# A change to a kernel

A Trainium2 kernel in Tile for eight cores. Each change is traced through the code before it is run; then its result is given, and at the end why.

## The inputs

From the reference program:

~~~python
kernel_name = 'mk_adj_resnorm_d2_adj_256_572df4'
def setup_float32(seed: int = 0):
    np.random.seed(seed)
    _w = jnp.asarray
    def _rec_inputs():
        import jax
        import jax.numpy as jnp
        _gk = jax.random.key(0)
        x = -0.0002928 + 1 * jax.random.normal(jax.random.fold_in(_gk, 1), (16, 1024, 256), jnp.float32)
        _a = jax.random.bernoulli(jax.random.fold_in(_gk, 2), 0.015625, (1024, 1024))
        _a = jnp.logical_or(_a, jnp.swapaxes(_a, -1, -2))
        _a = jnp.logical_or(_a, jnp.eye(1024, dtype=bool))
        _af = _a.astype(jnp.float32)
        _af = _af * jax.random.uniform(jax.random.fold_in(_gk, 3), (1024, 1024), jnp.float32, 0.05, 5.06092)
        adj = _af
        return x, adj
    x, adj = _rec_inputs()
    def _L0_gnn_setup():
        import jax, jax.numpy as jnp
        import numpy as np
        HEADS = 4
        key = jax.random.key(0)
        k1, k2, k3 = jax.random.split(key, 3)
        B, N, C = (16, 1024, 256)
        x = jax.random.normal(k1, (B, N, C), dtype=jnp.float32)
        para = jnp.ones((1, C, 32, 32), dtype=jnp.float32)
        adj = jax.random.normal(k2, (N, N), dtype=jnp.float32)
        kv_w = jax.random.normal(k3, (C, 2 * C), dtype=jnp.float32) * 0.02
        return {'x': x, 'para': para, 'adj': adj, 'kv_w': kv_w}
    _L0_gnn_all = _L0_gnn_setup()
    _L0_gnn_in = {k: v for k, v in _L0_gnn_all.items() if k in ('para', 'kv_w', )}
    del _L0_gnn_all
    def _L1_gnn_setup():
        import jax, jax.numpy as jnp
        import numpy as np
        N = 6890
        B = 32
        IN_DIM = 256
        HID_DIM = 128
        def _make_adj(key):
            a = jax.random.uniform(key, (N, N), dtype=jnp.float32)
            a = (a < 0.001).astype(jnp.float32)
            a = jnp.maximum(a, a.T)
            deg = jnp.sum(a, axis=1, keepdims=True)
            return a / jnp.maximum(deg, 1.0)
        def _graph_conv(x, adj, w_loop, w_neigh, b):
            loop = jnp.einsum('bnd,dh->bnh', x, w_loop)
            neigh = jnp.einsum('nm,bmh->bnh', adj, jnp.einsum('bnd,dh->bnh', x, w_neigh))
            return loop + neigh + b
        key = jax.random.key(0)
        k = jax.random.split(key, 8)
        s1 = 1.0 / np.sqrt(IN_DIM)
        s2 = 1.0 / np.sqrt(HID_DIM)
        return {'x': jax.random.normal(k[0], (B, N, IN_DIM), dtype=jnp.float32), 'adj': _make_adj(k[1]), 'w1_loop': jax.random.normal(k[2], (IN_DIM, HID_DIM), dtype=jnp.float32) * s1, 'w1_neigh': jax.random.normal(k[3], (IN_DIM, HID_DIM), dtype=jnp.float32) * s1, 'b1': jnp.zeros((HID_DIM,), dtype=jnp.float32), 'w2_loop': jax.random.normal(k[4], (HID_DIM, IN_DIM), dtype=jnp.float32) * s2, 'w2_neigh': jax.random.normal(k[5], (HID_DIM, IN_DIM), dtype=jnp.float32) * s2, 'b2': jnp.zeros((IN_DIM,), dtype=jnp.float32)}
    _L1_gnn_all = _L1_gnn_setup()
    _L1_gnn_in = {k: v for k, v in _L1_gnn_all.items() if k in ('w1_loop', 'w1_neigh', 'b1', 'w2_loop', 'w2_neigh', 'b2', )}
    del _L1_gnn_all
    return {
        "x": x,
        "adj": adj,
        "L0_gnn_para": _L0_gnn_in["para"],
        "L0_gnn_kv_w": _L0_gnn_in["kv_w"],
        "L1_gnn_w1_loop": _L1_gnn_in["w1_loop"],
        "L1_gnn_w1_neigh": _L1_gnn_in["w1_neigh"],
        "L1_gnn_b1": _L1_gnn_in["b1"],
        "L1_gnn_w2_loop": _L1_gnn_in["w2_loop"],
        "L1_gnn_w2_neigh": _L1_gnn_in["w2_neigh"],
        "L1_gnn_b2": _L1_gnn_in["b2"],
    }
def setup_inputs():
    return {k: jnp.asarray(v).astype(jnp.bfloat16) for k, v in setup_float32(0).items()}
~~~

## The kernel

This version passes the check below. Parts that the changes do not touch are left out, as marked.

~~~python
import concourse.bass as bass
import concourse.tile as tile
from concourse import mybir
from concourse.libnrt import (
    PhysicalAddress,
    get_dma_mask_from_physical,
    logical_to_physical_core_id,
)
from concourse.masks import make_identity
_N_CORES = 8
F32 = mybir.dt.float32
BF16 = mybir.dt.bfloat16
# ... lines 13 to 15 left out
NB = 2
N = 1024
C = 256
REC_LO = 1e-30
REC_HI = 1e26
def input_shard_spec():
    return {"x": (("core_a", "core_b", "hbm"), None, None)}
class Background:
    def __init__(self):
        self.gens = []
        self.ready = {}
        self.t = 0.0
        self.hold = None
    def push(self, gen, first=False):
        self.gens.insert(0 if first else len(self.gens), gen)
        self.ready[id(gen)] = self.t
    def _advance(self, gen):
        try:
# ... lines 34 to 44 stand in the diff
            gen = self.hold or next((g for g in self.gens if self.ready[id(g)] <= self.t), None)
            if gen is None:
                return
            self._advance(gen)
    def finish(self, gen):
        while gen in self.gens:
            ready = [g for g in self.gens if self.ready[id(g)] <= self.t]
            if self.hold:
                self._advance(self.hold)
            elif gen in ready:
                self._advance(gen)
            elif ready:
                self._advance(ready[0])
            else:
# ... lines 59 to 65 stand in the diff
                self._advance(gen)
def kernel(tc: tile.TileContext, ins: dict, outs: list) -> None:
    nc = tc.nc
    x, adj = ins["x"], ins["adj"]
    out = outs[0]
    kscale = (1.0 + 1e-06) / (8.0 + 1e-06)
    from contextlib import ExitStack
    with ExitStack() as ctx:
        const = ctx.enter_context(tc.sbuf_pool(name="const", bufs=1))
        keep = ctx.enter_context(tc.sbuf_pool(name="keep", bufs=1))
        psum = ctx.enter_context(tc.psum_pool(name="psum", bufs=3))
        ctx.enter_context(tc.manual_schedule(engines={mybir.EngineType.PE}))
        bg = Background()
        pid = nc.sync.partition_id()
        nc.scalar.preload_act_table(ACT.Exp)
        xT = [keep.tile([128, 2, N], BF16, name=f"xT{b}") for b in range(NB)]
        x_nat = [keep.tile([128, 8, C], BF16, name=f"xn{b}") for b in range(NB)]
        adj_n = keep.tile([128, 8, N], BF16, name="adj_n")
        adjT = keep.tile([128, 8, N], BF16, name="adjT")
        para = const.tile([128, 2, N], BF16, name="para")
        kvw = const.tile([128, 2, 2 * C], BF16, name="kvw")
        w1n = const.tile([128, 2, 128], BF16, name="w1n")
        w1l = const.tile([128, 2, 128], BF16, name="w1l")
        w2n = const.tile([128, C], BF16, name="w2n")
        w2l = const.tile([128, C], BF16, name="w2l")
        b1b = const.tile([128, 1], BF16, name="b1b")
        b1 = const.tile([128, 1], F32, name="b1")
        b2p = const.tile([128, C], BF16, name="b2p")
        ones = const.tile([128, 128], BF16, name="ones")
        ident = const.tile([128, 128], BF16, name="ident")
        mhalf = const.tile([128, 8], F32, name="mhalf")
# ... lines 97 to 101 left out
        nc.sync.dma_start(out=x_nat[0][:], in_=x[0].rearrange("(t p) c -> p t c", p=128))
# ... lines 103 to 106 left out
        nc.sync.dma_start(out=x_nat[1][:], in_=x[1].rearrange("(t p) c -> p t c", p=128))
        nc.vector.memset(ones[:], 1.0)
        nc.gpsimd.memset(mhalf[:], -0.5)
        make_identity(nc, ident[:])
        nc.sync.dma_start(out=w1n[:], in_=ins["L1_gnn_w1_neigh"][:, :].rearrange("(k p) m -> p k m", p=128))
# ... lines 112 to 114 left out
        nc.sync.dma_start(out=b1b[:], in_=ins["L1_gnn_b1"][:].unsqueeze(1))
# ... lines 116 to 119 left out
        c_bc = [keep.tile([128, 512 if b == 0 else N], F32, name=f"cbc{b}") for b in range(NB)]
# ... lines 121 to 124 left out
        recs = [keep.tile([128, 8, 4], F32, name=f"recs{b}") for b in range(NB)]
# ... lines 126 to 130 left out
        l1 = ctx.enter_context(tc.sbuf_pool(name="l1", bufs=1))
        stage = nc.dram_tensor("stage", [8, NB, N * C], BF16)
        def wtile(shape, dt=F32):
            return psum.tile(shape, dt, tag="w", name="w", bufs=2)
        def stile(shape):
            return psum.tile(shape, F32, tag="s", name="s")
        def evac(eng, out, in_):
            if eng == "a":
                nc.scalar.activation(out=out, in_=in_, func=ACT.Copy)
            else:
                nc.vector.tensor_copy(out=out, in_=in_)
        cps = {}
        def nb_part(b):
            w2 = wtile([128, 8])
            for t in range(8):
                for k in range(2):
                    nc.tensor.matmul(w2[:, t:t + 1], lhsT=xT[b][:, k, t * 128:(t + 1) * 128], rhs=ones[:, 0:1],
                                     start=(k == 0), stop=(k == 1))
            nc.vector.tensor_scalar(out=nbias[b][:], in0=w2[:], scalar1=-1.0 / 512.0, scalar2=None, op0=ALU.mult)
        def c_part(b, h, w):
            for k in range(2):
                nc.tensor.matmul(w, lhsT=ones[:], rhs=xT[b][:, k, h * 512:(h + 1) * 512], start=(k == 0), stop=(k == 1))
# ... lines 153 to 164 left out
        def v_part(b, t, w):
            for k in range(2):
                nc.tensor.matmul(w, lhsT=xT[b][:, k, t * 128:(t + 1) * 128], rhs=kvw[:, k, C:2 * C],
                                 start=(k == 0), stop=(k == 1))
        def v_evac(b, t0, t1_, w, eng):
            evac(eng, vA[b][:, t0:t1_, :, 0:64], w.rearrange("p t (h d) -> p t h d", h=4))
# ... lines 171 to 177 left out
        def vproj(b):
            for g in range(4):
                w = wtile([128, 2, C])
                for j in range(2):
                    v_part(b, g * 2 + j, w[:, j, :])
                v_evac(b, g * 2, g * 2 + 2, w[:], "v")
                yield "pe", 525
        wg = {}
        def wg_unit(b, h, u, sub_eng):
            th = ph.tile([128, 2, 512], F16, name="th", bufs=3)
            if h is None:
                nc.scalar.activation(out=th[:].rearrange("p a m -> p (a m)"), in_=c_bc[b][:], func=ACT.Tanh,
                                     bias=nbias[b][:, u:u + 1], scale=1.0 / 512.0)
                aj = adj_n[:, u, :].rearrange("p (a m) -> p a m", a=2)
            else:
                src = cps[b][:, 0:512] if h == 0 else c_bc[b][:]
                for j in range(2):
                    nc.scalar.activation(out=th[:, j, :], in_=src, func=ACT.Tanh,
                                         bias=nbias[b][:, 2 * u + j:2 * u + j + 1], scale=1.0 / 512.0)
# ... lines 197 to 235 left out
        flags = set()
        def after(f0, f1, gen):
            while f0 not in flags or f1 not in flags:
                yield "gap", 300
            yield from gen
        pre = {}
        Pt = {}
        sched = {"act": 0.0, "done": []}
        def act(ns):
            sched["act"] = max(sched["act"], bg.t) + ns
        def step(b, h, pr, mt):
            s = stile([128, 2, 512])
            for i in range(2):
                nc.tensor.matmul(s[:, i, :], lhsT=kT[b][i * 64:(i + 1) * 64, pr, mt * 128:(mt + 1) * 128],
                                 rhs=qT[b][i * 64:(i + 1) * 64, pr, h * 512:(h + 1) * 512], start=True, stop=True)
            p = pp.tile([128, 2, 512], BF16, name="p")
            nc.scalar.activation(out=p[:], in_=s[:], func=ACT.Exp, scale=float(kscale))
            Pt[b, h, pr, mt] = p
            if len(sched["done"]) >= 3:
                bg.t = max(bg.t, sched["done"][-3])
            bg.t += 263 if mt % 2 == 0 else 480
            sched["act"] = max(sched["act"], bg.t + 150) + 904
            sched["done"].append(sched["act"])
        def pre_tile(b, h):
            if (b, h) not in pre:
                pre[b, h] = l1.tile([128, 4, C], BF16, name="pre", bufs=2)
            return pre[b, h]
        def pv_norm(b, h, pr, i, w, j0, j1):
            rec = recs[b][:, (h * 2 + pr) * 2 + i, j0:j1]
            nc.vector.reciprocal(out=rec, in_=w[:, j0:j1, 64])
            c0 = pr * 128 + i * 64
            nc.vector.tensor_tensor(out=pre_tile(b, h)[:, j0:j1, c0:c0 + 64], in0=w[:, j0:j1, 0:64],
                                    in1=rec.unsqueeze(2).to_broadcast([128, j1 - j0, 64]), op=ALU.mult)
        def pv(b, h, pr):
            yield "gap", 1300
            ps = [Pt.pop((b, h, pr, mt)) for mt in range(8)]
            for i in range(2):
                w = wtile([128, 4, 65])
                for j in range(4):
                    for mt in range(8):
                        nc.tensor.matmul(w[:, j, :], lhsT=ps[mt][:, i, j * 128:(j + 1) * 128],
                                         rhs=vA[b][:, mt, pr * 2 + i, :], start=(mt == 0), stop=(mt == 7))
                    yield "hold", 290
                pv_norm(b, h, pr, i, w, 0, 4)
            flags.add(("pv", b, h, pr))
        def ln_stats(src, j0, j1, eps, mv, rs):
            n = j1 - j0
            st = l1.tile([128, 4, 6], F32, name="st", bufs=4)
            ve = l1.tile([128, 4], F32, name="ve", bufs=4)
            for j in range(n):
                nc.vector.bn_stats(out=st[:, j, :], in_=src[:, j, :])
            for j in range(n):
                nc.vector.bn_aggr(out=mv[:, j0 + j, :], in_=st[:, j, :])
            nc.vector.tensor_scalar(out=ve[:, 0:n], in0=mv[:, j0:j1, 1], scalar1=float(eps), scalar2=None, op0=ALU.add)
            nc.gpsimd.tensor_tensor(out=rs[:, j0:j1], in0=ve[:, 0:n], in1=mhalf[:, 0:n], op=ALU.pow)
        y3 = {}
        t1 = {}
        yT = {}
        hT = {}
        uT = {}
        def l1_tiles(b):
            if b not in yT:
                yT[b] = l1.tile([128, 2, N], BF16, name="yT", bufs=2)
                t1[b] = l1.tile([128, 8, 128], BF16, name="t1", bufs=2)
                hT[b] = l1.tile([128, N], BF16, name="h1T", bufs=2)
# ... lines 301 to 357 stand in the diff
            for mt in range(4):
                nc.tensor.matmul(w, lhsT=t1[b][:, mt, :], rhs=adjT[:, mt, h * 512:(h + 1) * 512],
                                 start=(mt == 0), stop=False)
                yield "hold", 263
            if h == 0:
                for k in range(2):
                    nc.tensor.matmul(w, lhsT=w1l[:, k, :], rhs=yT[b][:, k, 0:512], start=False, stop=False)
                yield "hold", 525
        def h1_b(b, h, w):
            if h == 1:
                for k in range(2):
                    nc.tensor.matmul(w, lhsT=w1l[:, k, :], rhs=yT[b][:, k, 512:1024], start=False, stop=False)
                yield "hold", 525
            for mt in range(4, 8):
                nc.tensor.matmul(w, lhsT=t1[b][:, mt, :], rhs=adjT[:, mt, h * 512:(h + 1) * 512],
                                 start=False, stop=(mt == 7))
                yield "hold", 263
        def h1_relu(b, h, w, eng):
            sl = slice(h * 512, (h + 1) * 512)
            if eng == "a":
                nc.scalar.activation(out=hT[b][:, sl], in_=w, func=ACT.Relu, bias=b1[:, 0:1])
# ... lines 379 to 395 stand in the diff
                yield "hold", 263
            evac(eng, uT[b][:, h * 512:(h + 1) * 512], w[:])
        def l1_mid(b):
            for h in range(2):
                w = wtile([128, 512])
                yield from h1_a(b, h, w[:])
                yield from h1_b(b, h, w[:])
                h1_relu(b, h, w[:], "v")
            yield "gap", 1300
            for h in range(2):
                yield from h1_tr(b, h, "v")
            yield "gap", 1300
            for h in range(2):
                yield from u_part(b, h, "v")
        zt = {}
        def z_pre(b, t, w):
            nc.tensor.matmul(w, lhsT=ones[:], rhs=b2p[:].unsqueeze(1).to_broadcast([128, 2, C]), start=True, stop=False)
            for j in range(2):
                nc.tensor.matmul(w[:, j, :], lhsT=hT[b][:, (t + j) * 128:(t + j + 1) * 128], rhs=w2l[:], start=False, stop=False)
        def l1_back(b, t, w, tail=False):
            for j in range(2):
                nc.tensor.matmul(w[:, j, :], lhsT=uT[b][:, (t + j) * 128:(t + j + 1) * 128], rhs=w2n[:], start=False,
                                 stop=(j == 1))
            r = l1.tile([128, 2, C], F32, name="r", bufs=3)
            nc.vector.scalar_tensor_tensor(out=r[:], in0=w, scalar=0.0, in1=y3[b, t // 4][:, t % 4:t % 4 + 2, :],
                                           op0=ALU.max, op1=ALU.add)
            mv = l1.tile([128, 2, 2], F32, name="mvb", bufs=4)
            rs = l1.tile([128, 2], F32, name="rsb", bufs=4)
            ln_stats(r[:], 0, 2, 4e-5, mv, rs)
            o = l1.tile([128, 2, C], BF16, name="o", bufs=4)
            if tail:
                nm = l1.tile([128, 2], F32, name="nm", bufs=4)
                nc.vector.scalar_tensor_tensor(out=nm[:], in0=mv[:, :, 0], scalar=-1.0, in1=rs[:], op0=ALU.mult, op1=ALU.mult)
            for j in range(2):
                if tail:
                    nc.scalar.activation(out=o[:, j, :], in_=r[:, j, :], func=ACT.Identity, scale=rs[:, j:j + 1],
                                         bias=nm[:, j:j + 1])
                else:
                    nc.vector.tensor_scalar(out=o[:, j, :], in0=r[:, j, :], scalar1=mv[:, j, 0:1], scalar2=rs[:, j:j + 1],
# ... lines 435 to 457 stand in the diff
            k_ = kT[b][:].rearrange("p a n -> p (a n)")
# ... lines 459 to 464 stand in the diff
                    fk = l1.tile([128, N], BF16, name="fk", bufs=1)
                    fv = l1.tile([128, 8, 130], BF16, name="fv", bufs=1)
                    nc.vector.tensor_copy(out=fq[:], in_=q_[:, bass.ds(pr * N + j * 128 + h * 512, 128)])
# ... lines 468 to 474 stand in the diff
                                             rhs=fk[i * 64:(i + 1) * 64, hh * 512:(hh + 1) * 512],
                                             start=True, stop=True)
                        mx = l1.tile([128, 1], F32, name="fmx", bufs=1)
                        nc.vector.tensor_reduce(out=mx[:], in_=s[:], op=ALU.max, axis=mybir.AxisListType.X)
                        nc.vector.tensor_scalar(out=mx[:], in0=mx[:], scalar1=-float(kscale), scalar2=None, op0=ALU.mult)
                        scr = l1.tile([128, 2 * N], BF16, name="scr", bufs=1)
                        fe, ft = scr[:, 0:N], scr[:, N:2 * N].rearrange("p (t c) -> p t c", t=8)
                        den = l1.tile([128, 1], F32, name="fden", bufs=1)
# ... lines 483 to 497 stand in the diff
        def l1_rest(b):
            yield from l1_mid(b)
            for t in range(0, 8, 2):
                w = wtile([128, 2, C])
                z_pre(b, t, w[:])
                yield "hold", 525
                l1_back(b, t, w[:])
                yield "pe", 263
        cc = ctx.enter_context(tc.collective(replica_groups=[list(range(8))], shared_outs=[stage[:]], sems=8))
        state = {"entered": False, "n": 0}
        def send(b, t0, nt, o):
# ... lines 509 to 511 left out
            sv = stage[:, b, lo * C:hi * C]
            ov = out[:, :, :].rearrange("(r b) n c -> b r n c", b=2)[b]
            nc.sync.dma_start(out=ov[0, lo:hi].rearrange("(t p) c -> p t c", p=128), in_=o[:])
            for arm in tc.SwitchCoreId([mybir.EngineType.Pool], n=256):
# ... lines 516 to 524 left out
                        ps = logical_to_physical_core_id(base + r, par, trn_type="TRN2")
                        total += get_dma_mask_from_physical(ps, root).bit_count()
                    cc.wait_inc(sem, total, acquire=[sv])
                else:
                    pa = PhysicalAddress.from_phys(root, node_id=arm.node_id_4)
                    cc.remote_dma(sv[rank].rearrange("(t p c) -> p t c", p=128, c=C), o[:], remote_sem=sem,
                                  pid=pa.pnc, routing_id=pa.rid,
                                  dma_engine_mask=get_dma_mask_from_physical(arm.pa.phys, root))
            state["entered"] = True
            with tc.If(pid == 0):
                nc.sync.dma_start(out=ov[1:8, lo:hi].rearrange("r (p f) c -> p r (f c)", p=128),
                                  in_=sv[1:8].rearrange("r (p f) -> p r f", p=128))
# ... lines 537 to 556 stand in the diff
            for h in range(2):
                k_part(0, kc, h, wk[kc][:, h * 512:(h + 1) * 512])
        for u in range(4):
            wg_unit(0, 0, u, "v")
# ... lines 561 to 583 stand in the diff
        bg.push(gA)
# ... lines 585 to 591 stand in the diff
            for g in need.get((b, h, pr), []):
                bg.finish(g)
            for mt in range(8):
                step(b, h, pr, mt)
                if mt % 2:
                    bg.fill(max(sched["done"][-2], bg.t + 1500))
            if (b, h, pr) != last:
                bg.push(pv(b, h, pr), first=True)
            if pr == 1 and (b, h) != (1, 1):
# ... lines 601 to 647 stand in the diff
~~~

## The check

Each version is built for the chip and then run in the instruction-level simulator with its race detector on. The run must end, and the outputs must be finite and agree with the reference within bounds. A version can fail by a data race, a semaphore race, a deadlock, NaN or inf, wrong values, a read of memory that it has not written, or a refusal by the build. The simulator fills memory that was never written with NaN and refuses most reads of bytes that still belong to an earlier tile. Tile gives a tile its slot at its first write; tiles of one tag take their slots in the order in which the code first writes them, while other ready work may be reordered; a deadlock over slots is found when the kernel is built.

## Change 1, to the kernel above

~~~diff
--- before.py
+++ after.py
@@ -34,11 +34,15 @@
             kind, ns = next(gen)
         except StopIteration:
             self.gens.remove(gen)
-            self.hold = None
+            if self.hold is gen:
+                self.hold = None
             return
         if kind != "gap":
             self.t += ns
-        self.hold = gen if kind == "hold" else None
+        if kind == "hold":
+            self.hold = gen
+        elif self.hold is gen:
+            self.hold = None
         self.ready[id(gen)] = self.t + (ns if kind == "gap" else 0)
     def fill(self, until):
         while self.t < until:
@@ -59,7 +63,9 @@
                 self.t = min(self.ready[id(g)] for g in self.gens)
     def flush(self):
         while self.gens:
-            gen = self.hold or next((g for g in self.gens if self.ready[id(g)] <= self.t), None)
+            first = self.gens[0]
+            gen = first if self.ready[id(first)] <= self.t else self.hold or next(
+                (g for g in self.gens if self.ready[id(g)] <= self.t), None)
             if gen is None:
                 self.t = min(self.ready[id(g)] for g in self.gens)
             else:
@@ -301,57 +307,49 @@
                 uT[b] = l1.tile([128, N], BF16, name="uT", bufs=2)
                 for h in range(2):
                     y3[b, h] = l1.tile([128, 4, C], BF16, name="y3", bufs=4)
-        def front_stats(b, h, tail):
-            p = pre_tile(b, h)
+        def mv_rs():
             mv = l1.tile([128, 4, 2], F32, name="mva", bufs=4)
             rs = l1.tile([128, 4], F32, name="rsa", bufs=4)
-            step_ = 2 if tail else 4
-            for j0 in range(0, 4, step_):
-                j1 = j0 + step_
-                nc.vector.tensor_tensor(out=p[:, j0:j1, :], in0=p[:, j0:j1, :], in1=x_nat[b][:, h * 4 + j0:h * 4 + j1, :],
-                                      op=ALU.add)
-                ln_stats(p[:, j0:j1, :], j0, j1, 1e-5, mv, rs)
-            return p, mv, rs
-        def l1_front(b, h, tail=False):
+            return mv, rs
+        def y_transpose(b, h, j0, n, y, w):
+            for ct in range(2):
+                for j in range(n):
+                    nc.tensor.transpose(w[:, ct, j * 128:(j + 1) * 128], y[:, j, ct * 128:(ct + 1) * 128], ident[:])
+        def t1_part(b, h, j0, n, w):
+            for j in range(n):
+                t = h * 4 + j0 + j
+                for k in range(2):
+                    nc.tensor.matmul(w[:, j, :], lhsT=yT[b][:, k, t * 128:(t + 1) * 128], rhs=w1n[:, k, :],
+                                     start=(k == 0), stop=(k == 1))
+        def y3_part(b, h, j0, n, y):
+            nc.gpsimd.tensor_scalar(out=y3[b, h][:, j0:j0 + n, :], in0=y, scalar1=3.0, scalar2=0.0, op0=ALU.mult, op1=ALU.add)
+        def l1_front(b, h):
             l1_tiles(b)
-            step_ = 2 if tail else 4
             yield "gap", 1000
             cb = guard_count(b, h)
-            p, mv, rs = front_stats(b, h, tail)
+            p = pre_tile(b, h)
+            mv, rs = mv_rs()
+            nc.vector.tensor_tensor(out=p[:], in0=p[:], in1=x_nat[b][:, h * 4:h * 4 + 4, :], op=ALU.add)
+            ln_stats(p, 0, 4, 1e-5, mv, rs)
             yield "gap", 1000
-            ci = guard_flag(cb)
+            ci = guard_flag(cb, wtile([128, 16])[:])
             yield "gap", 2500
             fallback(b, h, ci, p, mv, rs)
-            ys = {}
-            for j0 in range(0, 4, step_):
-                y = l1.tile([128, step_, C], BF16, name="y%d" % step_, bufs=2 if tail else 1)
-                for j in range(step_):
-                    nc.vector.tensor_scalar(out=y[:, j, :], in0=p[:, j0 + j, :], scalar1=mv[:, j0 + j, 0:1],
-                                            scalar2=rs[:, j0 + j:j0 + j + 1], op0=ALU.subtract, op1=ALU.mult)
-                ys[j0] = y
+            y = l1.tile([128, 4, C], BF16, name="y4", bufs=1)
+            for j in range(4):
+                nc.vector.tensor_scalar(out=y[:, j, :], in0=p[:, j, :], scalar1=mv[:, j, 0:1], scalar2=rs[:, j:j + 1],
+                                        op0=ALU.subtract, op1=ALU.mult)
             yield "gap", 1400
-            for j0 in range(0, 4, step_):
-                j1 = j0 + step_
-                y = ys[j0]
-                w = wtile([128, 2, step_ * 128], BF16)
-                for ct in range(2):
-                    for j in range(step_):
-                        nc.tensor.transpose(w[:, ct, j * 128:(j + 1) * 128], y[:, j, ct * 128:(ct + 1) * 128], ident[:])
-                n0 = (h * 4 + j0) * 128
-                evac("a" if tail else "v", yT[b][:, :, n0:n0 + step_ * 128], w[:])
-                nc.gpsimd.tensor_scalar(out=y3[b, h][:, j0:j1, :], in0=y[:], scalar1=3.0, scalar2=0.0, op0=ALU.mult, op1=ALU.add)
-                yield "pe", 150 * step_
+            w = wtile([128, 2, 512], BF16)
+            y_transpose(b, h, 0, 4, y, w)
+            evac("v", yT[b][:, :, h * 512:(h + 1) * 512], w[:])
+            y3_part(b, h, 0, 4, y[:])
+            yield "pe", 600
             yield "gap", 1000
-            for j0 in range(0, 4, step_):
-                j1 = j0 + step_
-                w = wtile([128, step_, 128])
-                for j in range(step_):
-                    t = h * 4 + j0 + j
-                    for k in range(2):
-                        nc.tensor.matmul(w[:, j, :], lhsT=yT[b][:, k, t * 128:(t + 1) * 128], rhs=w1n[:, k, :],
-                                         start=(k == 0), stop=(k == 1))
-                evac("v", t1[b][:, h * 4 + j0:h * 4 + j1, :], w[:])
-                yield "pe", 150 * step_
+            w = wtile([128, 4, 128])
+            t1_part(b, h, 0, 4, w)
+            evac("v", t1[b][:, h * 4:h * 4 + 4, :], w[:])
+            yield "pe", 600
             flags.add(("front", b, h))
             yield "gap", 1000
         def h1_a(b, h, w):
@@ -379,17 +377,17 @@
             else:
                 nc.vector.tensor_scalar(out=hT[b][:, sl], in0=w, scalar1=b1[:, 0:1], scalar2=0.0, op0=ALU.add, op1=ALU.max)
         hn = {}
-        def h1_tr(b, h, eng):
+        def h1_tr(b, h, eng, wt=None):
             if b not in hn:
                 hn[b] = l1.tile([128, 8, 128], BF16, name="h1n", bufs=2)
-            wt = wtile([128, 4, 128], BF16)
+            wt = wt or wtile([128, 4, 128], BF16)
             for j in range(4):
                 t = h * 4 + j
                 nc.tensor.transpose(wt[:, j, :], hT[b][:, t * 128:(t + 1) * 128], ident[:])
             evac(eng, hn[b][:, h * 4:(h + 1) * 4, :], wt[:])
             yield "pe", 280
-        def u_part(b, h, eng):
-            w = wtile([128, 512])
+        def u_part(b, h, eng, w=None):
+            w = w or wtile([128, 512])
             for mt in range(8):
                 nc.tensor.matmul(w[:], lhsT=hn[b][:, mt, :], rhs=adjT[:, mt, h * 512:(h + 1) * 512],
                                  start=(mt == 0), stop=(mt == 7))
@@ -435,23 +433,20 @@
                                             op0=ALU.subtract, op1=ALU.mult)
             send(b, t, 2, o)
         def guard_count(b, h):
+            cl = l1.tile([128, 16], F32, name="cl", bufs=2)
             ok = l1.tile([128, 16], BF16, name="ok", bufs=2)
-            ok2 = l1.tile([128, 16], BF16, name="ok2", bufs=2)
-            cnt = l1.tile([128, 1], F32, name="cnt", bufs=2)
-            cb = l1.tile([128, 1], BF16, name="cb", bufs=2)
             rv = recs[b][:, h * 4:(h + 1) * 4, :].rearrange("p a c -> p (a c)")
-            nc.vector.tensor_scalar(out=ok[:], in0=rv, scalar1=REC_LO, scalar2=None, op0=ALU.is_ge)
-            nc.vector.scalar_tensor_tensor(out=ok2[:], in0=rv, scalar=REC_HI, in1=ok[:], op0=ALU.is_le, op1=ALU.mult)
-            nc.vector.tensor_reduce(out=cnt[:], in_=ok2[:], op=ALU.add, axis=mybir.AxisListType.X)
-            nc.vector.tensor_copy(out=cb[:], in_=cnt[:])
-            return cb
-        def guard_flag(cb):
-            ci = l1.tile([128, 1], mybir.dt.int32, name="ci", bufs=2)
-            w = wtile([128, 1])
-            nc.tensor.matmul(w[:], lhsT=ones[:], rhs=cb[:], start=True, stop=True)
-            nc.vector.tensor_copy(out=ci[:], in_=w[:])
+            nc.gpsimd.tensor_scalar(out=cl[:], in0=rv, scalar1=REC_LO, scalar2=REC_HI, op0=ALU.max, op1=ALU.min)
+            nc.vector.tensor_tensor(out=ok[:], in0=cl[:], in1=rv, op=ALU.is_equal)
+            return ok
+        def guard_flag(ok, w):
+            cf = l1.tile([1, 1], F32, name="cf", bufs=2)
+            ci = l1.tile([1, 1], mybir.dt.int32, name="ci", bufs=2)
+            nc.tensor.matmul(w, lhsT=ones[:], rhs=ok[:], start=True, stop=True)
+            nc.vector.tensor_reduce(out=cf[:], in_=w[0:1, :], op=ALU.add, axis=mybir.AxisListType.X)
+            nc.vector.tensor_copy(out=ci[:], in_=cf[:])
             return ci
-        def fallback(b, h, ci, p, mv, rs):
+        def fallback(b, h, ci, p, mv, rs, own=False):
             ET = mybir.EngineType
             val = nc.values_load(ci[0:1, 0:1], engines=[ET.PE, ET.Activation, ET.DVE, ET.Pool, ET.SP])
             q_ = qT[b][:].rearrange("p a n -> p (a n)")
@@ -459,6 +454,8 @@
             v_ = vA[b][:].rearrange("p t a d -> p t (a d)")
             p_ = p[:].rearrange("p t c -> p (t c)")
             with tc.If(val < 128 * 16):
+                s = stile([128, N])
+                wto = stile([128, N]) if own else None
                 with tc.For_i(0, 8) as it:
                     j, pr = it // 2, it % 2
                     fq = l1.tile([128, 128], BF16, name="fq", bufs=1)
@@ -468,7 +465,6 @@
                     nc.vector.tensor_copy(out=fk[:], in_=k_[:, bass.ds(pr * N, N)])
                     nc.vector.tensor_copy(out=fv[:], in_=v_[:, :, bass.ds(pr * 130, 130)])
                     for i in range(2):
-                        s = stile([128, N])
                         for hh in range(2):
                             nc.tensor.matmul(s[:, hh * 512:(hh + 1) * 512],
                                              lhsT=fq[i * 64:(i + 1) * 64, :],
@@ -483,15 +479,18 @@
                         nc.scalar.activation(out=fe, in_=s[:], func=ACT.Exp, scale=float(kscale), bias=mx[:, 0:1],
                                              accum_out=den[:])
                         nc.vector.reciprocal(out=den[:], in_=den[:])
-                        wt = wtile([128, 8, 128], BF16)
+                        if own:
+                            wt = wto[:, 0:512].bitcast(BF16).rearrange("p (t c) -> p t c", t=8)
+                            wo = wto[:, 512:576]
+                        else:
+                            wt, wo = wtile([128, 8, 128], BF16)[:], wtile([128, 64])[:]
                         for mt in range(8):
                             nc.tensor.transpose(wt[:, mt, :], fe[:, mt * 128:(mt + 1) * 128], ident[:])
-                        nc.vector.tensor_copy(out=ft, in_=wt[:])
-                        wo = wtile([128, 64])
+                        nc.vector.tensor_copy(out=ft, in_=wt)
                         for mt in range(8):
-                            nc.tensor.matmul(wo[:], lhsT=ft[:, mt, :], rhs=fv[:, mt, i * 65:i * 65 + 64],
+                            nc.tensor.matmul(wo, lhsT=ft[:, mt, :], rhs=fv[:, mt, i * 65:i * 65 + 64],
                                              start=(mt == 0), stop=(mt == 7))
-                        nc.vector.tensor_scalar(out=p_[:, bass.ds(j * C + pr * 128 + i * 64, 64)], in0=wo[:],
+                        nc.vector.tensor_scalar(out=p_[:, bass.ds(j * C + pr * 128 + i * 64, 64)], in0=wo,
                                                 scalar1=den[:, 0:1], scalar2=None, op0=ALU.mult)
                 nc.vector.tensor_tensor(out=p[:], in0=p[:], in1=x_nat[b][:, h * 4:(h + 1) * 4, :], op=ALU.add)
                 ln_stats(p[:], 0, 4, 1e-5, mv, rs)
@@ -537,20 +536,20 @@
         def drain(g):
             for _ in g:
                 pass
-        junk = const.tile([128, 512], BF16, name="junk")
-        nc.vector.memset(junk[:], 1.0)
         wm = stile([128, N])
         def warm(n):
             for _ in range(n):
-                nc.tensor.matmul(wm[:, 0:256], lhsT=junk[:, 0:128], rhs=junk[:, 0:256], start=True, stop=True)
-        warm(15)
-        wc = stile([128, N])
+                nc.tensor.matmul(wm[:, 0:256], lhsT=ones[:], rhs=ones[:].unsqueeze(1).to_broadcast([128, 2, 128]),
+                                 start=True, stop=True)
+        warm(17)
+        nb_part(0)
+        wc = stile([128, 512])
         cps[0] = wc
-        c_part(0, 0, wc[:, 0:512])
-        nb_part(0)
-        c_part(0, 1, wc[:, 512:1024])
-        warm(4)
-        nc.vector.tensor_copy(out=c_bc[0][:], in_=wc[:, 512:1024])
+        c_part(0, 0, wc[:])
+        wc1 = wtile([128, 512])
+        c_part(0, 1, wc1[:])
+        nc.vector.tensor_copy(out=c_bc[0][:], in_=wc1[:])
+        warm(2)
         wk = [None, None]
         for kc in range(2):
             wk[kc] = stile([128, N])
@@ -561,23 +560,21 @@
         for kc in range(2):
             evac("a", kT[0][:, kc, :], wk[kc][:])
         wgs = [wtile([128, 512]) for _ in range(2)]
-        wv = [None, None]
-        for u in range(4):
-            for t in (2 * u, 2 * u + 1):
-                for ct in range(2):
-                    nc.tensor.matmul(wgs[ct][:], lhsT=x_nat[0][:, t, ct * 128:(ct + 1) * 128], rhs=wg[0, 0, t],
-                                     start=(t == 0), stop=(t == 7))
-            if u == 3:
-                break
-            if u >= 1:
-                wv[u - 1] = stile([128, 4, C])
-                for j in range(4):
-                    v_part(0, (u - 1) * 4 + j, wv[u - 1][:, j, :])
+        for t in range(8):
+            if t == 0:
+                nc.tensor.matmul(wgs[0][:, 0:256], lhsT=ones[:], rhs=ones[:].unsqueeze(1).to_broadcast([128, 2, 128]),
+                                 start=True, stop=True)
+                for _ in range(5):
+                    nc.tensor.matmul(wgs[0][:, 0:256], lhsT=ones[:],
+                                     rhs=ones[:].unsqueeze(1).to_broadcast([128, 2, 128]), start=True, stop=True)
+            for ct in range(2):
+                nc.tensor.matmul(wgs[ct][:], lhsT=x_nat[0][:, t, ct * 128:(ct + 1) * 128], rhs=wg[0, 0, t],
+                                 start=(t == 0), stop=(t == 7))
         for ct in range(2):
             g_evac(0, 0, ct, wgs[ct][:])
-        for g in range(2):
-            v_evac(0, g * 4, g * 4 + 4, wv[g][:], "a")
         gA = chain(wg_units(0, 1, "v"), gpart(0, 1))
+        gV = vproj(0)
+        bg.push(gV)
         gB = chain(cstats(1), wg_units(1, None, "p"), gpart(1, 0))
         gB2 = chain(kproj(1), vproj(1))
         gC = after(("g", 1, 0), ("g", 1, 0), gpart(1, 1))
@@ -585,7 +582,7 @@
         bg.push(gB)
         bg.push(gB2)
         bg.push(gC)
-        need = {(0, 1, 0): [gA], (1, 0, 0): [gB, gB2], (1, 1, 0): [gC]}
+        need = {(0, 0, 1): [gV], (0, 1, 0): [gA], (1, 0, 0): [gB, gB2], (1, 1, 0): [gC]}
         order = [(b, h, pr) for b in range(NB) for h in range(2) for pr in range(2)]
         last = order[-1]
         for (b, h, pr) in order:
@@ -601,47 +598,99 @@
                 bg.push(after(("pv", b, h, 0), ("pv", b, h, 1), l1_front(b, h)), first=True)
             if (b, h, pr) == (0, 1, 1):
                 bg.push(after(("front", 0, 0), ("front", 0, 1), l1_rest(0)))
-        def last_pv():
+        def stileb(shape):
+            return psum.tile(shape, BF16, tag="s", name="s")
+        def free(gen):
+            for kind, ns in gen:
+                yield ("pe" if kind == "hold" else kind), ns
+        def tail():
             b, h, pr = last
-            yield "gap", 700
+            l1_tiles(b)
+            p = pre_tile(b, h)
+            xh = x_nat[b][:, h * 4:h * 4 + 4, :]
+            mv, rs = mv_rs()
+            st = l1.tile([128, 4, 2, 6], F32, name="stt", bufs=1)
+            while ("pv", 1, 1, 0) not in flags:
+                yield "gap", 100
+            nc.vector.tensor_tensor(out=p[:, :, 0:128], in0=p[:, :, 0:128], in1=xh[:, :, 0:128], op=ALU.add)
+            for j in range(4):
+                nc.vector.bn_stats(out=st[:, j, 0, :], in_=p[:, j, 0:128])
             ps = [Pt.pop((b, h, pr, mt)) for mt in range(8)]
             wl = stile([128, 2, 512])
             wl = [wl[:, i, 0:260].rearrange("p (t d) -> p t d", d=65) for i in range(2)]
             for mt in range(8):
+                yield "gap", max(0, sched["done"][mt - 8] + 200 - bg.t)
                 for i in range(2):
                     for j in range(4):
                         nc.tensor.matmul(wl[i][:, j, :], lhsT=ps[mt][:, i, j * 128:(j + 1) * 128],
                                          rhs=vA[b][:, mt, pr * 2 + i, :], start=(mt == 0 and j == 0),
                                          stop=(mt == 7 and j == 3))
                 yield "pe", 290
+            rec = recs[b][:, (h * 2 + pr) * 2:(h * 2 + pr) * 2 + 2, :]
+            for i in range(2):
+                nc.vector.reciprocal(out=rec[:, i, :], in_=wl[i][:, :, 64])
+            ok = guard_count(b, h)
             for j0 in (0, 2):
-                for i in range(2):
-                    pv_norm(b, h, pr, i, wl[i], j0, j0 + 2)
-            flags.add(("pv", b, h, pr))
-        def tail():
+                for j in (j0, j0 + 1):
+                    for i in range(2):
+                        sl = slice(pr * 128 + i * 64, pr * 128 + i * 64 + 64)
+                        nc.vector.scalar_tensor_tensor(out=p[:, j, sl], in0=wl[i][:, j, 0:64], scalar=rec[:, i, j:j + 1],
+                                                       in1=xh[:, j, sl], op0=ALU.mult, op1=ALU.add)
+                    nc.vector.bn_stats(out=st[:, j, 1, :], in_=p[:, j, 128:256])
+                    nc.vector.bn_aggr(out=mv[:, j, :], in_=st[:, j].rearrange("p a c -> p (a c)"))
+                ve = l1.tile([128, 4], F32, name="ve", bufs=4)
+                nc.vector.tensor_scalar(out=ve[:, 0:2], in0=mv[:, j0:j0 + 2, 1], scalar1=1e-5, scalar2=None, op0=ALU.add)
+                nc.gpsimd.tensor_tensor(out=rs[:, j0:j0 + 2], in0=ve[:, 0:2], in1=mhalf[:, 0:2], op=ALU.pow)
             wh = stile([128, N])
-            for h in range(2):
-                yield from h1_a(1, h, wh[:, h * 512:(h + 1) * 512])
-            while ("front", 1, 1) not in flags:
-                yield "gap", 200
-            yield "gap", 600
-            for h in range(2):
-                yield from h1_b(1, h, wh[:, h * 512:(h + 1) * 512])
-                h1_relu(1, h, wh[:, h * 512:(h + 1) * 512], "va"[h])
-            yield "gap", 400
-            for h in range(2):
-                yield from h1_tr(1, h, "va"[h])
-            yield "gap", 600
-            zs = [stile([128, 4, C]) for _ in range(2)]
-            for h in range(2):
-                yield from u_part(1, h, "a")
-                for t in range(h * 4, h * 4 + 4, 2):
-                    z_pre(1, t, zs[t // 4][:, t % 4:t % 4 + 2, :])
+            while ("front", 1, 0) not in flags:
+                yield "gap", 100
+            yield from free(h1_a(1, 0, wh[:, 0:512]))
+            ci = guard_flag(ok, stile([128, 16])[:])
+            yield from free(h1_a(1, 1, wh[:, 512:1024]))
+            yield "gap", 1500
+            fallback(b, h, ci, p, mv, rs, own=True)
+            y = l1.tile([128, 4, C], BF16, name="y4", bufs=1)
+            nm = l1.tile([128, 4], F32, name="nm4", bufs=1)
+            nc.vector.scalar_tensor_tensor(out=nm[:], in0=mv[:, :, 0], scalar=-1.0, in1=rs[:], op0=ALU.mult, op1=ALU.mult)
+            for j in (0, 2, 1, 3):
+                if j < 2:
+                    nc.vector.tensor_scalar(out=y[:, j, :], in0=p[:, j, :], scalar1=mv[:, j, 0:1], scalar2=rs[:, j:j + 1],
+                                            op0=ALU.subtract, op1=ALU.mult)
+                else:
+                    nc.scalar.activation(out=y[:, j, :], in_=p[:, j, :], func=ACT.Identity, scale=rs[:, j:j + 1],
+                                         bias=nm[:, j:j + 1])
+            yield "gap", 900
+            for j0 in (0, 2):
+                w = stileb([128, 2, 256])
+                y_transpose(b, h, j0, 2, y[:, j0:j0 + 2, :], w)
+                n0 = (h * 4 + j0) * 128
+                evac("va"[j0 // 2], yT[b][:, :, n0:n0 + 256], w[:])
+                yield "pe", 270
+            y3_part(b, h, 0, 4, y[:])
+            yield "gap", 300
+            for j0 in (0, 2):
+                w = stile([128, 2, 128])
+                t1_part(b, h, j0, 2, w)
+                evac("va"[j0 // 2], t1[b][:, h * 4 + j0:h * 4 + j0 + 2, :], w[:])
+                yield "pe", 270
+            yield "gap", 300
+            for hh in range(2):
+                sl = wh[:, hh * 512:(hh + 1) * 512]
+                yield from free(h1_b(1, hh, sl))
+                h1_relu(1, hh, sl, "va"[hh])
+            for hh in range(2):
+                if hh == 0:
+                    yield "gap", 100
+                yield from h1_tr(1, hh, "va"[hh], stileb([128, 4, 128]))
+                yield "gap", 300
+            zs = [None, None]
+            for hh in range(2):
+                yield from free(u_part(1, hh, "av"[hh], stile([128, 512])))
+                zs[hh] = stile([128, 4, C])
+                for t in range(hh * 4, hh * 4 + 4, 2):
+                    z_pre(1, t, zs[hh][:, t % 4:t % 4 + 2, :])
+                for t in range(hh * 4, hh * 4 + 4, 2):
+                    l1_back(1, t, zs[hh][:, t % 4:t % 4 + 2, :], tail=True)
                 yield "pe", 1050
-            for t in range(0, 8, 2):
-                l1_back(1, t, zs[t // 4][:, t % 4:t % 4 + 2, :], tail=True)
-                yield "pe", 263
-        bg.push(after(("front", 1, 0), ("front", 1, 0), tail()), first=True)
-        bg.push(after(("pv", 1, 1, 0), ("pv", 1, 1, 1), l1_front(1, 1, tail=True)), first=True)
-        bg.push(last_pv(), first=True)
+        bg.push(tail(), first=True)
         bg.flush()
~~~

### Trace

1. Hunks in order.
- `Background`: `hold` is cleared only by its owner, and `flush` prefers `gens[0]` over the holder.
- `l1_front` loses its tail form. `mv_rs`, `y_transpose`, `t1_part` and `y3_part` are split out.
- `h1_tr` and `u_part` accept a given PSUM tile.
- The guard becomes clamp and compare, a 16-column matmul, then a reduction.
- `fallback` hoists `s` out of the loop. With `own` it uses `wto` (tag "s") in place of the "w" tiles.
- The start drops `junk`, `wc` shrinks to 512 columns and `wc1` takes tag "w". V projection for batch 0 becomes generator `gV`.
- The end becomes a single `tail()` that takes only "s" PSUM tiles.

2. PSUM total. Tag "s" has 3 slots of 4 KiB, which is 6 banks. Tag "w" has 2 slots of 2 KiB, which is 2 banks. The sum is 8 of 8. The new shapes fit: `[128, 2, 256]` BF16 is 1 KiB, `[128, 16]` F32 is 64 B, and `[128, 4, C]` F32 is 4 KiB.

3. Start, "s" slots. `wm`, `wc` and `wk[0]` fill three, and `wk[1]` needs a fourth. The last writer of `wm` is `warm(2)`, issued before the `wk` loop, so `wm` is released and nothing later uses it. `wc` stays for the Tanh reads through `cps[0]`; `cps[b][:, 0:512]` fits `[128, 512]` exactly. For h=1 the source is `c_bc[0]`, written from `wc1`.

4. Start, "w" slots. The order is `w2` (nb), `wc1`, `wgs[0]`, `wgs[1]`. `w2` is freed by the nbias op and `wc1` by the copy, both independent of later PE work. The six dummy matmuls write `wgs[0][:, 0:256]` with start and stop. The real t=0 matmul then has `start=(t == 0)` over all 512 columns, so the bits are cleared and the dummies overwritten. The warm matmuls read `ones`, which is memset earlier, so `junk` leaves no reader in the printed lines.

5. Is `vA[0]` written before pv(0,0,0) reads it? That pv is pushed after the eight steps of (0,0,0), with no fill between the push and the next `bg.finish(g)`. `need[(0, 0, 1)] = [gV]` finishes gV first. Its yields are "pe", so it is always ready, and a holder left from gA is drained first. pv is neither holder nor gV, so it is not advanced. All four `v_evac` calls are traced before pv's matmuls.

6. Guard arithmetic. `recs` rows h*4 to h*4+4 by 4 give 16 values. `cl` clamps them, and equality gives 1.0 for values in range. The ones matmul gives 128 per column over 16 columns, and the reduction gives 2048, exact in fp32. `val < 128 * 16` is then false. An infinite reciprocal clamps to 1e26 and compares unequal, so it is flagged. The Pool op touches only SBUF, and the PSUM read is by VectorE. `ci` is `[1, 1]` and is read at `[0:1, 0:1]`.

7. `hold` and deadlock over "w". Suppose `l1_rest(0)` holds an open `w` while the tail is advanced. The tail draws from `stile` or `stileb`: `h1_tr` gets `stileb`, `u_part` gets `stile`, and `fallback(own=True)` uses `wto`. It yields no "hold", because `free` renames them, and `elif self.hold is gen` leaves the other's hold in place. When the tail cannot run, the holder goes before everyone else. Could a non-tail `gens[0]` bypass a holder? Only after the tail ends. By then front(1,0) has set its flag, so at most `l1_rest(0)` does PE work, and it would be both first and holder.

8. "s" slots in the tail, in PE order.
- `wl` takes one. front(1,0) may run its fallback meanwhile with one `s`, giving 2.
- `wh` is first written after flag front(1,0), and the flag tile follows. With `wl`, that is at most 3.
- `wl` is read by DVE ops that wait on no later PE work.
- Fallback has `wh` + `s` + `wto` = 3, with `wl` and the flag tile already consumed.
- Then `wh` plus two rotating transpose or t1 tiles; then `u`, `zs[0]`, `u`, `zs[1]`, where each `u` is freed by its evac.
No fourth live tile appears.

9. Hoisted `s` and `wto`: first written inside `For_i`, declared in the `If`. Every read follows a write in the same trip, and the back edge is a full barrier. Bank split: `wto[:, 0:512].bitcast(BF16)` gives 1024 elements = 8 × 128 in bank 0, and `wto[:, 512:576]` lies in bank 1. The transpose output is BF16 like its input. How the builder places a slot claimed in an inner block is not printed; nothing in the lines makes it illegal.

10. Tail attention. `wl[i]` is columns 0:260 of bank i. The start flag is only at mt=0, j=0, so j=1..3 overwrite on clear bits and later mt accumulate. The two i groups lie in different banks. `done[mt - 8]` for mt 0..7 indexes -8..-1, the last block. `rec` covers rows 6:8, written by `reciprocal` before `guard_count` reads rows 4:8. Rows 4 and 5 came from pv(1,1,0), whose flag was awaited.

11. Tail layer norm. Columns 0:128 get x added and stats in `st[:, j, 0, :]`. Columns 128:256 get `wl*rec + x`, since pr=1 gives `sl` 128:192 and 192:256, with stats in `st[:, j, 1, :]`. `bn_aggr` receives 12 values from two equal counts. `rs` is written 0:2 and then 2:4, and `nm` needs all four. A taken fallback rewrites all of p and adds x once. The ACT form is p·rs − mean·rs, matching the DVE form.

12. Layer 1 tail. `h1_a(1, 0)` reads t1 tiles 0..3 and yT 0:512 after front(1,0). `h1_b` reads t1 4..7 and yT 512:1024 after the tail's evacs. Each `wh` half is its own bank with one start. u then `z_pre` then `l1_back`: each t pair fills one bank of `zs`, started by the bias matmul. `hn[1]` is complete before either `u_part`.

13. Slots and names in SBUF. "pre" has 2 slots; (1,1) is already claimed by pv(1,1,0). "mva" has 4 slots for four users. "y4" has one slot, and its front(1,0) readers are traced earlier. `wt = wt or ...` relies on a tile object being truthy, the normal Python case. Additions are a few hundred bytes against removed `junk` and `y2`. The flag ("front", 1, 1) is no longer set, and its only waiter is removed.

14. Weighing: no fault is met on the printed lines. The riskiest new access is the tail's PSUM use interleaved with a held "w" tile. It is closed by `fallback(b, h, ci, p, mv, rs, own=True)` together with the all-"s" tiles counted in step 8. The residual risk is a slot deadlock or builder refusal around the hoisted tiles. The forecast is a pass.

Verdict before the run: it passes the check (chance of passing: 75 in 100).

### Result

The version passed the check.

## Why change 1 passed

A near version deadlocked:

~~~text
concourse.bass_interp.DeadlockException: Deadlock detected!
Tile w_2007 (needed by I-1978, BassTileConditionalBlock from kernel.py::456) is waiting for a slot of tag 'w' (without tag= or offset=, a tile's tag is its name) of pool 'psum' (bufs=2); only 1 of that tag's slots is held (by w_1947), but this control-flow block can't start until as many are free as its body uses.
If the tiles on a line above must be live at the same time, raise bufs= for their tag or give some of them another tag.
Core 0, ins I-2072, InstTensorScalarPtr from kernel.py::650 deadlocked waiting for instruction I-2065, InstBNStatsAggregate from kernel.py::294 to complete in instruction I-2072
[cut]
~~~

From that version to this one (the hunks that bear on the fault; one other is left out):

~~~diff
--- before.py
+++ after.py
@@ -447,5 +447,5 @@
             nc.vector.tensor_copy(out=ci[:], in_=cf[:])
             return ci
-        def fallback(b, h, ci, p, mv, rs):
+        def fallback(b, h, ci, p, mv, rs, own=False):
             ET = mybir.EngineType
             val = nc.values_load(ci[0:1, 0:1], engines=[ET.PE, ET.Activation, ET.DVE, ET.Pool, ET.SP])
@@ -455,4 +455,6 @@
             p_ = p[:].rearrange("p t c -> p (t c)")
             with tc.If(val < 128 * 16):
+                s = stile([128, N])
+                wto = stile([128, N]) if own else None
                 with tc.For_i(0, 8) as it:
                     j, pr = it // 2, it % 2
@@ -479,13 +480,16 @@
                                              accum_out=den[:])
                         nc.vector.reciprocal(out=den[:], in_=den[:])
-                        wt = wtile([128, 8, 128], BF16)
+                        if own:
+                            wt = wto[:, 0:512].bitcast(BF16).rearrange("p (t c) -> p t c", t=8)
+                            wo = wto[:, 512:576]
+                        else:
+                            wt, wo = wtile([128, 8, 128], BF16)[:], wtile([128, 64])[:]
                         for mt in range(8):
                             nc.tensor.transpose(wt[:, mt, :], fe[:, mt * 128:(mt + 1) * 128], ident[:])
-                        nc.vector.tensor_copy(out=ft, in_=wt[:])
-                        wo = wtile([128, 64])
+                        nc.vector.tensor_copy(out=ft, in_=wt)
                         for mt in range(8):
-                            nc.tensor.matmul(wo[:], lhsT=ft[:, mt, :], rhs=fv[:, mt, i * 65:i * 65 + 64],
+                            nc.tensor.matmul(wo, lhsT=ft[:, mt, :], rhs=fv[:, mt, i * 65:i * 65 + 64],
                                              start=(mt == 0), stop=(mt == 7))
-                        nc.vector.tensor_scalar(out=p_[:, bass.ds(j * C + pr * 128 + i * 64, 64)], in0=wo[:],
+                        nc.vector.tensor_scalar(out=p_[:, bass.ds(j * C + pr * 128 + i * 64, 64)], in0=wo,
                                                 scalar1=den[:, 0:1], scalar2=None, op0=ALU.mult)
                 nc.vector.tensor_tensor(out=p[:], in0=p[:], in1=x_nat[b][:, h * 4:(h + 1) * 4, :], op=ALU.add)
@@ -645,5 +649,5 @@
             yield from free(h1_a(1, 1, wh[:, 512:1024]))
             yield "gap", 1500
-            fallback(b, h, ci, p, mv, rs)
+            fallback(b, h, ci, p, mv, rs, own=True)
             y = l1.tile([128, 4, C], BF16, name="y4", bufs=1)
             nm = l1.tile([128, 4], F32, name="nm4", bufs=1)
~~~

The riskiest place is the tail's `fallback` while `l1_rest(0)` may hold an open "w" tile. `flush` runs `gens[0]`, the tail, ahead of `self.hold` whenever the tail is ready, and PE follows the traced order under `tc.manual_schedule`.

The near version took `wt` and `wo` from `wtile` inside that block. Its message gives the rule: the block "can't start until as many are free as its body uses". Tag "w" has 2 slots, the body uses both (`wt` and `wo` for each `i`), and `w_1947` held one. Likely `w_1947` was a tile that `l1_rest(0)` held open, in `h1_a`, `h1_b`, `u_part` or between `z_pre` and `l1_back`, whose remaining matmuls were traced after the block, so it could not be freed. The message does not name its owner.

The passing version calls `fallback(b, h, ci, p, mv, rs, own=True)`, which puts both uses in `wto`. The block then needs two "s" slots, `s` and `wto`. With `wh` live that makes 3 of 3; `wl` and the flag tile are freed by earlier reads.

Blocks from `l1_front` still use "w" tiles. They are reached only through `self.hold or next(...)` or the same priority in `fill` and `finish`, so no other generator has a held tile open there. Tile found the near version's deadlock while building, so nothing reached a chip.

The trace in hindsight. Steps 7 and 8 decided it: the tail takes only "s" PSUM tiles, and `wh`, `s` and `wto` make exactly 3. Step 7 says that the holder goes before everyone but the tail, but it does not apply this to the `l1_front` fallbacks, which still take both "w" slots and are safe for that reason. Step 8 counts the slots correctly but lacks the rule that a block needs all the slots that the tiles first written in its body take to be free before it starts.

The pass settles step 9's doubt about `s` and `wto` first written in an inner block. It does not by itself prove the truthiness of a tile in `wt or wtile(...)`, which step 13 assumed: a falsy tile would take a "w" tile instead, outside any block, and that need not fail. Steps 3 and 4 cover a start whose helper lines are partly left out. Whether the simulated inputs ever take the fallback arm is not shown.

To carry over. When a scheduler change lets one generator run while another holds an open PSUM tile, check each conditional block in it: every slot that the tiles first written in its body take must be free at the block's start without PE work traced later, since PE follows the traced order under `tc.manual_schedule`.
